# A change to a kernel

A Trainium2 kernel in raw Bass. Each change is traced through the code before it is run; then its result is given, and at the end why.

## The kernel

This version passes the check below. Parts that the changes do not touch are left out, as marked.

~~~python
import concourse.bass as bass
from concourse import mybir
from contextlib import ExitStack
def kernel_body(
    nc: bass.Bass,
    x: bass.AP,
    src: bass.AP,
    dst: bass.AP,
    edge_attr: bass.AP,
    edge_type: bass.AP,
    edge_weight: bass.AP,
    W1n: bass.AP,
    b1n: bass.AP,
    W2n: bass.AP,
    b2n: bass.AP,
    W1e: bass.AP,
    b1e: bass.AP,
    W2e: bass.AP,
    b2e: bass.AP,
    res_w: bass.AP,
    dp_scale: bass.AP,
    gamma: bass.AP,
# ... lines 23 to 27 left out
):
# ... lines 29 to 31 left out
    ALU = mybir.AluOpType
    ACT = mybir.ActivationFunctionType
    AX = mybir.AxisListType
    P = 128
    N, F = x.shape
    E, DE = edge_attr.shape
    R, B = w_comp.shape
    H = W1n.shape[1]
    SLOPE, EPS = 0.1, 1e-5
    assert F == 64 and H == P and DE * 4 == P and B == 4 and 2 * F == P
    NB = -(-N // P)
    PAIRS = NB // 2
    assert NB == 2 * PAIRS and PAIRS % 2 == 1
    J = 4
    ST = P * J
    FULL = E // ST
    TAIL_P = (E - FULL * ST) // J
    assert TAIL_P * J == E - FULL * ST and 0 < TAIL_P < P
    BODY = 10
    BODIES = FULL // BODY
    assert FULL == BODY * BODIES
    TILES = FULL + 1
    V = 2
    HALF = BODY // V
    TURN = 2 * HALF
    LAST = FULL // V
    LOOPS = LAST // TURN
    assert LAST * V == FULL and LAST == LOOPS * TURN + HALF and BODIES == 2 * LOOPS + 1
    CH, REST = 5, 3
    CHUNKS = (NB - REST) // CH + 1
    assert CH * (CHUNKS - 1) + REST == NB and REST <= CH and CH * F <= 512
    EARLY = 3
    MAIN_ROWS = (CHUNKS - 1) * CH * P
    LAST_P, LAST_R = divmod(N - MAIN_ROWS, REST)
    assert LAST_P < P and 0 < LAST_R and CHUNKS % 2 == 0
    RC = FULL // P
    R_REST = FULL - RC * P
    node_table = nc.dram_tensor("node_table", (NB * P, F), f32, kind="Internal").ap()
    rel_table = nc.dram_tensor("rel_table", (NB * P * R, F), f32, kind="Internal").ap()
    src_begin = src[0 : BODY * ST].rearrange("(s p j) -> p s j", p=P, j=J)
    weight_flat = edge_weight.rearrange("e o -> (e o)")
    attr_groups = edge_attr[0 : FULL * ST, :].rearrange("(g s p r) k -> g p s (r k)", s=HALF, p=P, r=V * J)
    attr_rest = edge_attr[FULL * ST : E, :].rearrange("(p j) k -> p (j k)", j=J)
    ctx = ExitStack()
    with ctx:
        def sb(name, shape, dt=f32):
            return ctx.enter_context(nc.sbuf_tensor(name, shape, dt))
        def pb(name, shape, dt=f32):
            return ctx.enter_context(nc.psum_tensor(name, shape, dt))
        def sem(name):
            return ctx.enter_context(nc.semaphore(name))
        x_sb = sb("x_sb", [P, NB, F])
        acc = sb("acc", [P, 2, (NB + 1) * P])
        work = sb("work", [P, NB * F])
# ... lines 86 to 100 left out
        assert at_w + 2 * CH <= NB * F - P
        DST, SRC, TYPE, WEIGHT = range(4)
        RCH = RC + 2
        raw_lists = acc[:, 1, 0 : 4 * RCH * ST].rearrange("p (n c e) -> p n c e", n=4, c=RCH)
        int_lists = acc[:, 1, 0 : 3 * RCH * ST].bitcast(i32).rearrange("p (n c e) -> p n c e", n=3, c=RCH)
        src_turned = acc[:, 1, 4 * RCH * ST : 4 * RCH * ST + TILES * J].bitcast(i32).rearrange("p (t j) -> p t j", j=J)
        at_terms = 4 * RCH * ST + TILES * J
        rel_terms = acc[0:F, 1, at_terms : at_terms + R * F].rearrange("p (r f) -> p r f", r=R)
        rel_rows = acc[:, 1, 0 : CH * R * F].rearrange("p (b q) -> p b q", b=CH)
        fresh = acc[:, 1, CH * R * F : CH * (R + 1) * F].rearrange("p (b f) -> p b f", b=CH)
        to_turn = acc[:, 1, CH * (R + 1) * F : CH * (R + 1) * F + CH * P]
        rows = sb("rows", [P, BODY, J, F])
        attr = sb("attr", [P, 2, HALF, V * J * DE])
        src_ix = sb("src_ix", [P, BODY, J], i32)
        rel = sb("rel", [P, TILES + 1, J])
        row_ix = sb("row_ix", [P, TILES, J], i32)
        enorm = sb("enorm", [P, TILES, J])
        x_pair = rows[:, 0, :, :].rearrange("p (k b) f -> p k (b f)", k=2)
        attrT = sb("attrT", [P, V * P])
        node_xT = [attrT[:, 0:P], rows[:, 1, 0:2, :].rearrange("p j f -> p (j f)")]
        low = sb("low", [P, 2, 2 * P])
        hid = sb("hid", [P, 2, 2 * P])
        low_pair = low[:, :, :].rearrange("p k n -> p (k n)")
        hid_pair = hid[:, :, :].rearrange("p k n -> p (k n)")
        rel_pairs = rel[:, :, :].rearrange("p (q t) j -> p q (t j)", t=V)
        ident = sb("ident", [P, P])
        fold = sb("fold", [P, F])
        iota_i = work_i[:, NB * F - P : NB * F]
# ... lines 129 to 170 left out
        var = norm_stats[:, 1, :]
        ps_T = pb("ps_T", [P, 512])
        ps_z = pb("ps_z", [P, 512])
        ps_o = [pb(f"ps_o{k}", [P, 512]) for k in range(2)]
# ... lines 175 to 178 left out
        iota_ps = ps_x[:, 2 * P : 3 * P]
        ps_xT = ps_T[:, V * P : (V + 1) * P]
        sums = [[[ps_agg0, ps_agg1], [ps_agg0, ps_agg1]], [[ps_agg0, ps_agg1], [ps_z, ps_T]]]
        ps_span = [ps_agg0, ps_agg1]
        ps_rel = [ps_fin, ps_agg0]
        centred = ps_fin[:, 0 : CH * F].rearrange("p (b f) -> p b f", f=F)
        inv_std = ps_fin[:, CH * F : CH * F + CH]
        node_z = [ps_z, ps_x]
        node_psT = [ps_T, ps_agg0]
        list_banks = [ps_o[0], ps_o[1], ps_z, ps_fin]
        s_hidden_const = sem("s_hidden_const")
# ... lines 190 to 229 left out
        s_out = sem("s_out")
        attr_loaded = [sem(f"attr_loaded{h}") for h in range(2)]
        src_first = sem("src_first")
        gathered = [[sem(f"gathered{l}_{u}") for u in range(BODY)] for l in range(2)]
        transposed = sem("transposed")
        attr_copied = sem("attr_copied")
        mm1_done = sem("mm1_done")
        low_ready = sem("low_ready")
        hid_ready = sem("hid_ready")
        mm2_done = sem("mm2_done")
        msg_ready = [[sem(f"msg_ready{l}_{v}") for v in range(V)] for l in range(2)]
        weights_staged = sem("weights_staged")
        rel_moved = [sem(f"rel_moved{l}") for l in range(2)]
        copies_begun = sem("copies_begun")
        norms_begun = sem("norms_begun")
        products_begun = sem("products_begun")
        loads_begun = sem("loads_begun")
        scattered = [[sem(f"scattered{l}_{v}") for v in range(V)] for l in range(2)]
        added = [[sem(f"added{l}_{v}") for v in range(V)] for l in range(2)]
        half_done = [sem(f"half_done{l}") for l in range(2)]
        x_onehot_ready = [sem(f"x_onehot_ready{l}") for l in range(2)]
        x_scattered = [sem(f"x_scattered{l}") for l in range(2)]
        x_added = [sem(f"x_added{l}") for l in range(2)]
        chunk_steps = sem("chunk_steps")
        var_ready = sem("var_ready")
        std_ready = sem("std_ready")
        root_tables = sem("root_tables")
        normed = [sem(f"normed{l}") for l in range(2)]
        fin_read = [sem(f"fin_read{l}") for l in range(2)]
        block_copied = [sem(f"block_copied{l}") for l in range(2)]
# ... lines 260 to 263 left out
        MM2_LEAD, SUM_LEAD, ADD_LEAD = 1, 2, [2, 3]
        def is_fixed(p):
            return isinstance(p, int)
        def pairs_of(halves):
            if is_fixed(halves) and halves >= BODIES:
                return LAST - HALF + EARLY if halves == BODIES else LAST + 1
            return halves * HALF
        def blocks_in(c):
            return REST if is_fixed(c) else CH
        def width(p):
            return 1 if is_fixed(p) and p == LAST else V
        def next_chunk(engine, done, limit, k, work_on):
            engine.reg_load(limit, final[0:1, bass.ds(k, 1)])
            with engine.If(engine.snap(done) < engine.snap(limit)):
                work_on(engine.snap(done, min_val=0, max_val=CHUNKS - 2))
                engine.reg_add(done, done, 1)
        def part_of_chunk(engine, done, limit, k, part, work_on):
            engine.reg_load(limit, final[0:1, bass.ds(k, 1)])
            with engine.If(engine.snap(done) < engine.snap(limit)):
                work_on(engine.snap(done, min_val=0, max_val=CHUNKS - 2), PARTS[part])
                if part == len(PARTS) - 1:
                    engine.reg_add(done, done, 1)
        def remaining_chunks(engine, done, limit, work_on):
            engine.reg_load(limit, final[0:1, BODIES + 1 : BODIES + 2])
            with engine.While(lambda: engine.snap(done) < engine.snap(limit)):
                work_on(engine.snap(done, min_val=0, max_val=CHUNKS - 2))
                engine.reg_add(done, done, 1)
            work_on(CHUNKS - 1)
        def along_partitions(a):
            return a.rearrange("(p o) -> p o", o=1)
        def to_all(a, n):
            return a.rearrange("(o f) -> o f", o=1).to_broadcast([P, n])
        HIDDEN_CONSTS = (
            (W1n_d[0:F, 0, :], W1n),
# ... lines 298 to 300 left out
        NODE_CONSTS = (
# ... lines 302 to 304 left out
        SCALE_CONSTS = (
# ... lines 306 to 309 left out
        EDGE_CONSTS = tuple(
            (W1e_d[(2 * pr + h) * DE : (2 * pr + h + 1) * DE, pr, h * F : h * F + F], W1e)
            for pr in range(2) for h in range(2)
        ) + (
# ... lines 314 to 316 left out
            (b1e_c[F:P, :], along_partitions(b1e)),
            (gamma_r[:], to_all(gamma, F)),
            (beta_r[:], to_all(beta, F)),
            (hbias_r[:], to_all(h_bias, F)),
            (basis[:], rel_basis.rearrange("b i o -> i b o")),
            (wcomp_r[:].rearrange("p r b -> p (r b)"), to_all(w_comp.rearrange("r b -> (r b)"), R * B)),
        )
        ZERO_PARTS = 12
        ZERO_PART = (NB + 1) * P // ZERO_PARTS
        ZERO_FIRST, CAST_FIRST, PARTS_AT, REL_W_FIRST = 2, 27, 12, 17
        SPANS_AT = (32, 33, 35, 36, 38, 39, 41, 42, 44, 45)
        NORM_AFTER = 1
        PARTS = ((0, 2), (2, 4), (4, CH))
        PART_AFTER = (2, 3, 4)
        FIRST = CH
        CUT = 6 * CH
        NODE_STORES = CHUNKS // 2 + 1
        TILE_GATHERS = 16 * J
        @block.sync
        def _(sp):
            x_main = x[0:MAIN_ROWS, :].rearrange("(c p b) f -> p c (b f)", p=P, b=CH)
            x_slots = x_sb[:, 0 : NB - REST, :].rearrange("p (c b) f -> p c (b f)", b=CH)
            in_first, in_main = FIRST // CH, CUT // CH
            sp.dma_start(x_slots[:, 0:in_first, :], x_main[:, 0:in_first, :]).then_inc(s_x_first, 16)
            sp.wait_ge(s_zero, 4)
# ... lines 342 to 351 left out
            ).then_inc(s_x_rest, 16)
            def load_list(n, a):
                o = raw_lists if n == WEIGHT else int_lists
                sp.dma_start(
                    o[:, n, 0:RC, :], a[0 : RC * P * ST].rearrange("(c p e) -> p c e", c=RC, p=P)
                ).then_inc(list_loaded[n], 16)
                sp.dma_start(
                    o[0:R_REST, n, RC, :], a[RC * P * ST : FULL * ST].rearrange("(p e) -> p e", e=ST)
                ).then_inc(list_loaded[n], 16)
                sp.dma_start(
                    o[0:1, n, RC + 1, 0 : TAIL_P * J], a[FULL * ST : E].rearrange("(o e) -> o e", o=1)
                ).then_inc(list_loaded[n], 16)
            def load_attr(h, g):
                sp.dma_start(attr[:, h, :, :], attr_groups[g]).then_inc(attr_loaded[h], 16)
            def load_attr_tail():
                sp.dma_start(attr[0:TAIL_P, 1, 0, 0 : J * DE], attr_rest).then_inc(attr_loaded[1], 16)
            done, limit = (sp.alloc_register(f"sp_{n}") for n in ("done", "limit"))
            rel_chunks = rel_table[0 : MAIN_ROWS * R].rearrange("(c p b r) f -> c p b (r f)", b=CH, p=P, r=R)
            rel_last = rel_table[MAIN_ROWS * R :].rearrange("(p b r) f -> p b (r f)", p=P, r=R)
            out_chunks = out[0:MAIN_ROWS, :].rearrange("(c p b) f -> c p b f", b=CH, p=P)
            def store_rel(c):
                parts = [(b, b + 1) for b in range(REST)] if is_fixed(c) else [(0, CH)]
                for lo, hi in parts:
                    sp.wait_ge(rel_staged, c * CH + hi)
                    sp.sem_inc(loads_begun, 1)
                    table = rel_last if is_fixed(c) else rel_chunks[c]
                    sp.dma_start(table[:, lo:hi, :], rel_rows[:, lo:hi, :]).then_inc(table2_ready, 16)
            def store_out(c):
                sp.wait_ge(normed[1], c + 1)
                if isinstance(c, int):
                    lo = c * CH
                    sp.dma_start(
                        out[MAIN_ROWS : N - LAST_R, :].rearrange("(p b) f -> p b f", b=REST), x_sb[0:LAST_P, lo:NB, :]
                    ).then_inc(s_out, 16)
                    sp.dma_start(
                        out[N - LAST_R : N, :].rearrange("(p b) f -> p b f", p=1),
                        x_sb[LAST_P : LAST_P + 1, lo : lo + LAST_R, :],
                    ).then_inc(s_out, 16)
                    return
                sp.dma_start(out_chunks[c], x_sb[:, bass.ds(c * CH, CH), :]).then_inc(s_out, 16)
            def layer0_loads():
                sp.reg_mov(done, 0)
                with sp.Fori(0, LOOPS - 1) as i:
                    for h in range(2):
                        sp.wait_ge(transposed, i * TURN + (h + 1) * HALF)
                        load_attr(h, i * 2 + (2 + h))
                        next_chunk(sp, done, limit, i * 2 + h, store_rel)
                sp.wait_ge(transposed, (BODIES - 2) * HALF)
                load_attr(0, BODIES - 1)
                next_chunk(sp, done, limit, BODIES - 3, store_rel)
                sp.wait_ge(transposed, (BODIES - 1) * HALF)
                load_attr_tail()
                next_chunk(sp, done, limit, BODIES - 2, store_rel)
            def layer1_stores():
                sp.reg_mov(done, 0)
                with sp.Fori(0, BODIES - 1) as i:
                    sp.wait_ge(added[1][1], i * HALF + (HALF + ADD_LEAD[1]))
                    next_chunk(sp, done, limit, i + 1, store_out)
            for o, a in SCALE_CONSTS:
                sp.dma_start(o, a).then_inc(s_scale_const, 16)
            for o, a in EDGE_CONSTS:
                sp.dma_start(o, a).then_inc(s_edge_const, 16)
            sp.dma_start(src_ix[:, :, :], src_begin).then_inc(src_first, 16)
            for h in range(2):
                load_attr(h, h)
            for n, a in enumerate((dst, src, edge_type, weight_flat)):
                load_list(n, a)
            sp.wait_ge(s_b2e, 1)
            for q in range(V * J):
                sp.dma_start(b2e_3[:, q * F : (q + 1) * F], b2e_parts[:, :, :]).then_inc(s_b2e3, 16)
            two = 2 * CH
            table_v = node_table[0 : MAIN_ROWS - CH * P, :].rearrange("(i c p b) f -> i p c (b f)", c=2, p=P, b=CH)
            with sp.Fori(0, CHUNKS // 2 - 1) as i:
                sp.wait_ge(node_out, i * CH + CH)
                sp.dma_start(
                    table_v[i], xt_all[:, bass.ds(i * two, two), :].rearrange("p (c b) f -> p c (b f)", c=2)
                ).then_inc(table_ready, 16)
# ... lines 429 to 443 left out
        def _(pool):
# ... lines 445 to 447 left out
            nc.gpsimd.memset(x_sb[:, NB - REST :, :], 0.0).then_inc(s_zero, 1)
            nc.gpsimd.memset(ident[:], 0.0).then_inc(s_pool, 1)
            nc.gpsimd.iota(iota_i, pattern=[[1, P]], base=0, channel_multiplier=0).then_inc(s_pool, 1)
            nc.gpsimd.memset(zero_c[:], 0.0).then_inc(s_pool, 1)
            pool.wait_ge(s_pool, 3)
            nc.gpsimd.affine_select(
                out=ident[:], in_=ident[:], compare_op=ALU.not_equal, fill=1.0, base=0,
                pattern=[[-1, P]], channel_multiplier=1,
            ).then_inc(s_pool, 1)
# ... lines 457 to 459 left out
            def stage(q):
                if q >= 2:
                    pool.wait_ge(node_T, q - 1)
                nc.gpsimd.tensor_copy(
                    x_pair[:, q % 2, :], x_sb[:, 2 * q : 2 * q + 2, :].rearrange("p b f -> p (b f)")
                ).then_inc(node_staged, 1)
            def zero(k):
                nc.gpsimd.memset(acc[:, 0, k * ZERO_PART : (k + 1) * ZERO_PART], 0.0).then_inc(acc_zeroed, 1)
            def cast(n, c):
                if c == 0:
                    pool.wait_ge(list_loaded[n], 16 * 3)
                rows_c, m = ((P, ST), (R_REST, ST), (1, TAIL_P * J))[max(0, c - RC + 1)]
                nc.gpsimd.tensor_copy(
                    raw_lists[0:rows_c, n, c, 0:m], int_lists[0:rows_c, n, c, 0:m]
                ).then_inc(dst_cast if n == DST else lists_cast, 1)
# ... lines 475 to 486 left out
            def gather(l, t):
# ... lines 488 to 490 left out
                else:
                    lists = src_ix if t < BODY else src_turned
                if l == 0 and t == 0:
                    pool.wait_ge(src_first, 16)
                if l == 0 and t == BODY:
                    pool.wait_ge(list_taken, 5)
                if t >= BODY:
                    pool.wait_ge(msg_ready[l][t % V], (t - BODY) // V + 1 + MSG_LEAD)
                n = P if t < FULL else TAIL_P
                for j in range(J):
                    nc.gpsimd.indirect_dma_start(
# ... lines 502 to 512 left out
        def _(act):
# ... lines 514 to 520 left out
            def node_copy(q, k):
                act.wait_ge(node_T, q + 1)
                nc.scalar.copy(node_xT[k], node_psT[k][:, 0:P]).then_inc(node_copied, 1)
            def node_lower(q, k):
                act.wait_ge(node_mm1, q + 1)
                nc.scalar.activation(
                    low[:, k, :], node_z[k][:, 0 : 2 * P], ACT.Identity, bias=b1n_low[:], scale=SLOPE
                ).then_inc(node_low, 1)
# ... lines 529 to 537 left out
            node_lower(PAIRS - 1, 0)
            act.wait_ge(s_edge_const, 16 * len(EDGE_CONSTS))
            nc.scalar.mul(b1e_low[:], b1e_c[:], SLOPE).then_inc(s_setup, 1)
            act.wait_ge(s_setup, 2)
            lead = act.alloc_register("act_lead")
            def count(p):
                return lead
            def edge_copy(p):
                w = width(p) * P
                act.wait_ge(transposed, p + 1 if is_fixed(p) else count(p))
                if width(p) == V:
                    nc.scalar.copy(
                        attrT[:, :].rearrange("k (t q c) -> k c t q", t=V, c=V),
                        ps_T[:, 0:w].rearrange("k (c t q) -> k c t q", t=V, c=V),
                    ).then_inc(attr_copied, 1)
                else:
                    nc.scalar.copy(attrT[:, 0:w], ps_T[:, 0:w]).then_inc(attr_copied, 1)
            def edge_lower(p):
                act.wait_ge(mm1_done, p + 1 + MM1_LEAD if is_fixed(p) else count(p))
                nc.scalar.activation(
                    low_pair, ps_z[:, :], ACT.Identity, bias=b1e_low[:], scale=SLOPE
                ).then_inc(low_ready, 1)
            def step(p):
                if not is_fixed(p):
                    edge_lower(p)
                    edge_copy(p)
                    act.reg_add(lead, lead, 1)
                    return
                if p + 2 <= LAST:
                    edge_lower(p + 2)
                if p + 3 <= LAST:
                    edge_copy(p + 3)
            def stage_weights(k, h, n):
                nc.scalar.copy(
                    ps_o[h][:, 0 : n * J],
                    enorm[:, bass.ds(k * BODY, n), :].rearrange("p t j -> p (t j)"),
                ).then_inc(weights_staged, 1)
            copied, rooted, limit = (act.alloc_register(f"act_{n}") for n in ("copied", "rooted", "limit"))
            tabled = act.alloc_register("act_tabled")
            def root(count, n):
                act.wait_ge(var_ready, count)
                of_blocks = var[:, 0:n]
                nc.scalar.activation(of_blocks, of_blocks, ACT.Sqrt, bias=eps_c[:], scale=1.0 / F).then_inc(std_ready, 1)
            def copy_blocks(l, c, halves):
                if isinstance(c, int):
                    return
                act.wait_ge(half_done[l], halves)
                act.wait_ge(added[l][1], pairs_of(halves) + ADD_LEAD[1])
                act.wait_ge(block_turned[l], c * CH + 1)
                nc.scalar.copy(
                    to_turn.rearrange("k (b p) -> k b p", b=CH),
                    acc[:, 0, bass.ds(c * (CH * P), CH * P)].rearrange("k (p b) -> k b p", b=CH),
                ).then_inc(block_copied[l], 1)
            def copy0(c, halves):
                copy_blocks(0, c, halves)
                if isinstance(c, int):
                    act.wait_ge(block_turned[0], c * CH + (REST + 1))
                else:
                    act.wait_ge(block_copied[0], c + 1)
                act.sem_inc(root_tables, 1)
                n = (REST + 1 if is_fixed(c) else CH) * P
                nc.scalar.copy(
                    acc[:, 0, bass.ds(c * (CH * P), n)], zero_c[:].to_broadcast([P, n])
                ).then_inc(chunk_zeroed, 1)
            def roots0(c):
                for norm in range(2):
                    root(c * 2 + (norm + 1), blocks_in(c))
            def finish1(c, halves):
                copy_blocks(1, c, halves)
                root(c + (2 * CHUNKS + 1), blocks_in(c))
            def rel_copies(c, part=None):
                lo, hi = part or (0, blocks_in(c))
                if lo == 0:
# ... lines 611 to 613 left out
                    act.wait_ge(table2_ready, c * 16)
                    act.sem_inc(copies_begun, 1)
                def turned(b):
                    act.wait_ge(x_turned, c * CH + (b + 1))
                    nc.scalar.copy(xT[:, b % 2, :], ps_xT[0:F, :]).then_inc(xT_ready, 1)
# ... lines 619 to 624 left out
            def finish0(c):
                copy0(c, BODIES + 1)
                roots0(c)
                rel_copies(c)
            act.wait_ge(s_pads, 2)
            for n, o in ((SRC, src_turned), (WEIGHT, enorm)):
                for c, bank in enumerate(list_banks):
# ... lines 632 to 634 left out
                    nc.scalar.copy(o[:, c * P : c * P + t, :], turned[:, 0:t, :]).then_inc(list_taken, 1)
                nc.scalar.copy(o[0:TAIL_P, FULL, :], turned[0:TAIL_P, t, :]).then_inc(list_taken, 1)
            act.reg_mov(tabled, 0)
            act.reg_mov(copied, 0)
# ... lines 639 to 646 left out
            def half_of_layer0(k, pairs):
                for u, p in enumerate(pairs):
                    step(p)
                    if u == NORM_AFTER:
                        next_chunk(act, rooted, limit, k, roots0)
                    if u in PART_AFTER:
                        part_of_chunk(act, tabled, limit, k, PART_AFTER.index(u), rel_copies)
# ... lines 654 to 674 left out
            def half_of_layer1(i, h):
                act.wait_ge(msg_ready[1][1], i * TURN + ((h + 1) * HALF + MSG_LEAD))
                k = i * 2 + (2 + h)
                stage_weights(k, h, 1 if is_fixed(k) and k == BODIES else BODY)
                next_chunk(act, copied, limit, i * 2 + (h + 1), lambda c: finish1(c, i * 2 + (h + 1)))
# ... lines 680 to 687 left out
        def _(dve):
            steps = [0]
            def link(ins):
                steps[0] += 1
                ins.then_inc(s_dve, 1)
                dve.wait_ge(s_dve, steps[0])
# ... lines 694 to 698 left out
            def node_hidden(q, k):
                dve.wait_ge(node_low, q + 1)
                nc.vector.scalar_tensor_tensor(
                    hid[:, k, :], node_z[k][:, 0 : 2 * P], b1n_c[:], low[:, k, :], ALU.add, ALU.max
                ).then_inc(node_hid, 1)
            def node_store(q, k):
                dve.wait_ge(node_mm2, q + 1)
                nc.vector.tensor_tensor(
                    xt_all[:, bass.ds(q * 2, 2), :],
                    ps_o[k][:, 0 : 2 * F].rearrange("p (b f) -> p b f", b=2),
                    b2n_r[:].rearrange("p (o f) -> p o f", o=1).to_broadcast([P, 2, F]),
                    ALU.add,
                ).then_inc(node_out, 1)
            def take_part(t):
                link(nc.vector.tensor_copy(b2e_parts[:, t, :], (b2e_res if t else b2e_f)[:]))
                if t == 2:
                    dve.sem_inc(s_b2e, 1)
            def take_rest(t):
                link(nc.vector.tensor_copy(b2e_up[:], b2e_parts[:, t, :]))
                link(nc.vector.tensor_tensor(b2e_res[:], (b2e_res if t else b2e_f)[:], b2e_up[:], ALU.subtract))
            def rel_term(b):
                if b == 0:
                    dve.wait_ge(s_edge_const, 16 * len(EDGE_CONSTS))
                link(nc.vector.tensor_tensor(
                    rel_terms if b else rel_w[:],
                    basis[:, b : b + 1, :].to_broadcast([F, R, F]),
                    wcomp_r[0:F, :, b : b + 1].to_broadcast([F, R, F]),
                    ALU.mult))
            def rel_add(b):
                link(nc.vector.tensor_tensor(rel_w[:], rel_w[:], rel_terms, ALU.add))
                if b == B - 1:
                    dve.sem_inc(rel_w_ready, 1)
            def span(v, c):
                if v == 0 and c == 0:
                    dve.wait_ge(dst_cast, RCH)
                rows_c, m = ((P, ST), (R_REST, ST), (1, TAIL_P * J))[max(0, c - RC + 1)]
                link(nc.vector.tensor_reduce(
                    spans[0:rows_c, c, v : v + 1], raw_lists[0:rows_c, DST, c, 0:m], axis=AX.X, op=(ALU.min, ALU.max)[v]))
# ... lines 737 to 776 left out
            def relative(o, turned, t, n):
                rows_p = o.shape[0]
                return nc.vector.tensor_tensor(
                    o, turned,
                    base[0:rows_p, t : t + n].rearrange("p (t o) -> p t o", o=1).to_broadcast([rows_p, n, J]),
                    ALU.subtract,
                )
# ... lines 784 to 817 left out
            def row_of(o, sources, types):
                return nc.vector.scalar_tensor_tensor(o, sources, float(R), types, ALU.mult, ALU.add)
# ... lines 820 to 835 left out
            def count(p, ahead, offset):
                return p + 1 + ahead + offset if is_fixed(p) else lead
            def span_of(p, r):
                dve.reg_load(
                    [further[r]] + window[r][0 : width(p)],
                    control[0:1, bass.ds(p, 1), 0 : 1 + width(p)].rearrange("p o v -> p (o v)"),
                )
            def one_hot(o, r, q):
                return nc.vector.tensor_tensor(
                    o,
                    iota_ps.rearrange("p (o n) -> p o n", o=1).to_broadcast([P, q, P]),
                    r.rearrange("p (j o) -> p j o", o=1).to_broadcast([P, q, P]),
                    ALU.is_equal,
                )
            def add_window(first, bank, at):
                for g in range(2):
                    f = slice(g * F, (g + 1) * F)
                    a = acc[f, 0, bass.ds(first, P)]
                    last = nc.vector.tensor_tensor(a, a, bank[f, at + g * P : at + (g + 1) * P], ALU.add)
                return last
            def window_of(r, t):
                return dve.snap(window[r][t], min_val=0, max_val=NB * P)
            def add_sums(l, p, u, v):
                dve.wait_ge(scattered[l][v], count(p, 0, SUM_LEAD))
                add_window(window_of(u % 2, v), sums[l][u % 2][v], 0).then_inc(added[l][v], 1)
# ... lines 861 to 885 left out
            def main_one_hot(p, r):
                q = width(p) * J
                of_pair = rel_pairs[:, bass.ds(p, 1), 0:q].rearrange("p o j -> p (o j)")
                one_hot(onehot[:, r, 0:q, :], of_pair, q)
            def edge_hidden(p):
                dve.wait_ge(low_ready, count(p, 0, 0))
                nc.vector.scalar_tensor_tensor(
                    hid_pair, ps_z[:, :], b1e_c[:], low_pair, ALU.add, ALU.max
                ).then_inc(hid_ready, 1)
# ... lines 895 to 927 left out
            def over_features(ap, n):
                return ap[:, 0:n].rearrange("p (b o) -> p b o", o=1).to_broadcast([P, n, F])
            def over_blocks(ap, n):
                return ap.rearrange("p (o f) -> p o f", o=1).to_broadcast([P, n, F])
            def in_chunk(c, l):
                taken = [0]
                def link_c(ins):
                    taken[0] += 1
                    ins.then_inc(chunk_steps, 1)
                    first = c * STEPS0 if l == 0 else c * STEPS1 + CHUNKS * STEPS0
                    dve.wait_ge(chunk_steps, first + taken[0])
                return link_c, taken
# ... lines 940 to 983 left out
            def last_step(l):
                dve.wait_ge(added[l][1], LAST + ADD_LEAD[1])
                add_sums(l, LAST, HALF, 0)
                dve.wait_ge(added[l][0], LAST + 1 + ADD_LEAD[0])
                dve.sem_inc(added[l][1], 1)
                extras(l, LAST, HALF % 2)
                dve.sem_inc(half_done[l], 1)
# ... lines 991 to 1021 left out
            def half(l, k, h, first, finish_chunk):
                for u in range(HALF):
                    (step0, step1)[l](first + u, h * HALF + u)
                    if u == NORM_AFTER:
                        next_chunk(dve, done, limit, k, finish_chunk)
                dve.sem_inc(half_done[l], 1)
            def layer(l, finish_chunk):
# ... lines 1029 to 1041 left out
                for u in range(HALF):
# ... lines 1043 to 1045 left out
                    if u == EARLY - 1:
                        dve.sem_inc(half_done[l], 1)
                        next_chunk(dve, done, limit, BODIES, finish_chunk)
                last_step(l)
# ... lines 1050 to 1055 left out
            layer(1, finish1)
        @block.tensor
        def _(pe):
            pe.wait_ge(s_pool, 5)
            def node_transpose(q, k):
                pe.wait_ge(node_staged, q + 1)
                nc.tensor.transpose(node_psT[k][:, 0:P], x_pair[:, k, :], ident[:]).then_inc(node_T, 1)
            def node_first(q, k):
                pe.wait_ge(node_copied, q + 1)
                for b in range(2):
                    last = nc.tensor.matmul(
                        node_z[k][:, b * P : (b + 1) * P], W1n_d[:, b, :], node_xT[k], start=True, stop=True
                    )
                last.then_inc(node_mm1, 1)
            def node_second(q, k):
                pe.wait_ge(node_hid, q + 1)
                for b in range(2):
                    last = nc.tensor.matmul(
                        ps_o[k][:, b * F : (b + 1) * F], hid[:, k, b * P : (b + 1) * P], W2n_s[:],
                        start=True, stop=True,
                    )
                last.then_inc(node_mm2, 1)
# ... lines 1078 to 1094 left out
            for v in range(2):
                for c in range(RCH):
                    rows_c = (P, R_REST, 1)[max(0, c - RC + 1)]
                    at = FULL if c == RCH - 1 else c * P
                    last = nc.tensor.matmul(
                        ps_span[v][:, at : at + rows_c],
                        spans[0:rows_c, c, v : v + 1].to_broadcast([rows_c, P]),
                        ident[0:rows_c, 0:rows_c], start=True, stop=True,
                    )
            last.then_inc(s_bcast, 1)
            def turn(n, c):
                bank, rows_c = list_banks[min(c, RC)], (P, R_REST, 1)[max(0, c - RC + 1)]
                m, at = (TAIL_P, R_REST) if c == RCH - 1 else (P, 0)
                by_column = raw_lists[0:rows_c, n, c, :].rearrange("p (e j) -> p e j", j=J)
                for j in range(J):
                    last = nc.tensor.transpose(
                        bank[0:m, j * P + at : j * P + at + rows_c], by_column[:, 0:m, j], ident[0:rows_c, 0:rows_c])
                return last
            def bank_free(n, c):
                if n == SRC:
                    pe.wait_ge(rel_taken, c + 1)
                elif n == TYPE:
                    pe.wait_ge(list_taken, c + 1 if c < RC else 5)
                elif n == WEIGHT:
                    pe.wait_ge(row_taken, c + 1)
            pe.wait_ge(node_out, PAIRS)
            for n in (DST, SRC, TYPE, WEIGHT):
                if n == WEIGHT:
                    pe.wait_ge(list_loaded[WEIGHT], 16 * 3)
                elif n != DST:
                    pe.wait_ge(lists_cast, RCH * n)
                for c in range(RC):
                    bank_free(n, c)
                    turn(n, c).then_inc(list_turned, 1)
                bank_free(n, RC)
                turn(n, RC)
                turn(n, RC + 1).then_inc(list_turned, 1)
            further, left, x_done, lead = (pe.alloc_register(f"pe_{n}") for n in ("further", "left", "x_done", "lead"))
            def count(p, offset):
                return p + 1 + offset if is_fixed(p) else lead
            def attr_transpose(p, u, turns):
                if u % HALF == 0:
                    pe.wait_ge(attr_loaded[u // HALF % 2], (turns + 1) * 16)
                for t in range(width(p)):
                    last = nc.tensor.transpose(
                        ps_T[:, t * P : (t + 1) * P], attr[:, u // HALF % 2, u % HALF, t * P : (t + 1) * P], ident[:])
                last.then_inc(transposed, 1)
            def edge_first(p):
                w = width(p) * P
                pe.wait_ge(attr_copied, count(p, 0))
                for pr in range(2):
                    last = nc.tensor.matmul(
                        ps_z[:, pr * V * P : pr * V * P + w], W1e_d[:, pr, :], attrT[:, 0:w], start=True, stop=True
                    )
                last.then_inc(mm1_done, 1)
            def edge_second(p, u):
                w, bank = width(p), ps_o[u % 2]
                pe.wait_ge(hid_ready, count(p, HID_LEAD))
                nc.tensor.matmul(
                    bank[:, 0 : w * J * F], ones_3[:], b2e_3[:, 0 : w * J * F], start=True, stop=False,
                    skip_group_check=True,
                )
                for t in range(w):
                    for pr in range(2):
                        at, z = (t * 2 + pr) * P, (pr * V + t) * P
                        last = nc.tensor.matmul(
                            bank[:, at : at + P], hid_pair[:, z : z + P], W2e_d[:],
                            start=False, stop=(t == w - 1 and pr == 1), skip_group_check=True,
                        )
                last.then_inc(mm2_done, 1)
            def sum_by_target(data, hot, bank):
                for jj in range(2):
                    last = nc.tensor.matmul(
                        bank[:, 0 : 2 * P], data[:, 2 * jj : 2 * jj + 2, :], hot[:, 2 * jj : 2 * jj + 2, :],
                        start=(jj == 0), stop=(jj == 1),
                    )
                return last
            def scatter(l, p, r):
                pe.reg_load(further, control[0:1, bass.ds(p, 1), 0:1].rearrange("p o v -> p (o v)"))
                for t in range(width(p)):
                    pe.wait_ge(msg_ready[l][t], count(p, MSG_LEAD))
                    of_tile = slice(t * J, (t + 1) * J)
                    sum_by_target(msg[:, r, of_tile, :], onehot[:, r, of_tile, :], sums[l][r][t]).then_inc(
                        scattered[l][t], 1)
                with pe.While(lambda: pe.snap(further) > 0):
                    pe.reg_load(left, control[0:1, bass.ds(p, 1), 3:4].rearrange("p o v -> p (o v)"))
                    pe.reg_sub(further, further, left)
                    for t in range(width(p)):
                        if t:
                            pe.reg_mov(left, further)
# ... lines 1185 to 1192 left out
            def step0(p, u, i):
                scatter(0, p, u % 2)
                if not is_fixed(p) or p + 2 <= LAST:
                    edge_second(p + 2, u)
                if not is_fixed(p) or p + 3 <= LAST:
                    edge_first(p + 3)
                if not is_fixed(p) or p + 4 <= LAST:
                    attr_transpose(p + 4, (u + 4) % TURN, i + (u + 4) // TURN)
                if not is_fixed(p):
                    pe.reg_add(lead, lead, 1)
            done, limit, tabled = (pe.alloc_register(f"pe_{n}") for n in ("done", "limit", "tabled"))
            def finish(l, c):
# ... lines 1205 to 1210 left out
                for b in range(blocks_in(c)):
                    if isinstance(c, int):
                        block = acc[:, 0, MAIN_ROWS : MAIN_ROWS + REST * P].rearrange("k (p b) -> k b p", b=REST)[:, b, :]
                    else:
                        block = to_turn[:, b * P : (b + 1) * P]
                    nc.tensor.matmul(
                        ps_fin[:, b * F : (b + 1) * F], block, fold[:], start=True, stop=True,
                    ).then_inc(block_turned[l], 1)
            def finish0(c):
                finish(0, c)
            def finish1(c):
                finish(1, c)
            def rel_products(c, pairs, part=None):
                lo, hi = part or (0, blocks_in(c))
                pe.wait_ge(added[0][0], pairs + ADD_LEAD[0])
                pe.wait_ge(normed[0], c + 1)
                pe.sem_inc(products_begun, 1)
                def turned(b):
                    nc.tensor.matmul(
                        ps_xT[0:F, :], fresh[:, b, :], ident[:], start=True, stop=True,
                    ).then_inc(x_turned, 1)
# ... lines 1232 to 1242 left out
            def finish_whole0(c):
                finish0(c)
                rel_products(c, LAST + 1)
# ... lines 1246 to 1266 left out
            def half0(k, h, i, first):
                for u in range(HALF):
                    step0(first + u, h * HALF + u, i)
                    if u in PART_AFTER:
                        part_of_chunk(
                            pe, tabled, limit, k, PART_AFTER.index(u), lambda c, part: rel_products(c, first + (u + 1), part))
# ... lines 1273 to 1291 left out
            def half1(h, first):
                for u in range(HALF):
                    scatter(1, first + u, (h * HALF + u) % 2)
                    if not is_fixed(first):
                        pe.reg_add(lead, lead, 1)
                    if is_fixed(first) and u == EARLY - 1:
                        next_chunk(pe, done, limit, BODIES, finish1)
# ... lines 1299 to 1305 left out
_INS = ['x', 'src', 'dst', 'edge_attr_32', 'edge_type_8', 'edge_weight1', 'L0_gnn_W1n', 'L0_gnn_b1n', 'L0_gnn_W2n',
        'L0_gnn_b2n', 'L0_gnn_W1e', 'L0_gnn_b1e', 'L0_gnn_W2e', 'L0_gnn_b2e', 'L0_gnn_res_w', 'L0_gnn_dp_scale',
        'L0_gnn_gamma', 'L0_gnn_beta', 'L1_gnn_weight', 'L1_gnn_w_comp', 'L1_gnn_h_bias']
_OUTS = [((12500, 64), 'float32')]
def kernel(**inputs):
# ... lines 1311 to 1316 left out
    for name in _INS:
        a = _np.ascontiguousarray(inputs[name])
        arrays[f"in_{name}_dram"] = a
        args.append(nc.dram_tensor(f"in_{name}_dram", a.shape, _mybir.dt.from_np(a.dtype), kind="ExternalInput").ap())
    for i, (shape, dtype) in enumerate(_OUTS):
        dt = _mybir.dt.from_np(_np.dtype(dtype))
        args.append(nc.dram_tensor(f"out_{i}_dram", shape, dt, kind="ExternalOutput").ap())
# ... lines 1324 to 1328 left out
~~~

## The check

Each version is built for the chip and then run in the instruction-level simulator with its race detector on. The run must end, and the outputs must be finite and agree with the reference within bounds. A version can fail by a data race, a semaphore race, a deadlock, NaN or inf, wrong values, a read of memory that it has not written, or a refusal by the build. The simulator fills memory that was never written with NaN and refuses most reads of bytes that still belong to an earlier tile.

## Change 1, to the kernel above

~~~diff
--- before.py
+++ after.py
@@ -70,7 +70,11 @@
     rel_table = nc.dram_tensor("rel_table", (NB * P * R, F), f32, kind="Internal").ap()
     src_begin = src[0 : BODY * ST].rearrange("(s p j) -> p s j", p=P, j=J)
     weight_flat = edge_weight.rearrange("e o -> (e o)")
-    attr_groups = edge_attr[0 : FULL * ST, :].rearrange("(g s p r) k -> g p s (r k)", s=HALF, p=P, r=V * J)
+    QUADS, QH = HALF, P // 2
+    attr_turns = edge_attr[0 : LOOPS * TURN * V * ST, :].rearrange("(i s p r) k -> i p s (r k)", s=QUADS, p=P, r=2 * V * J)
+    attr_end = edge_attr[LOOPS * TURN * V * ST : FULL * ST, :]
+    attr_quads = attr_end[0 : 4 * V * ST, :].rearrange("(s p r) k -> p s (r k)", s=2, p=P)
+    attr_pair = attr_end[4 * V * ST :, :].rearrange("(p r) k -> p (r k)", p=QH)
     attr_rest = edge_attr[FULL * ST : E, :].rearrange("(p j) k -> p (j k)", j=J)
     ctx = ExitStack()
     with ctx:
@@ -110,7 +114,7 @@
         fresh = acc[:, 1, CH * R * F : CH * (R + 1) * F].rearrange("p (b f) -> p b f", b=CH)
         to_turn = acc[:, 1, CH * (R + 1) * F : CH * (R + 1) * F + CH * P]
         rows = sb("rows", [P, BODY, J, F])
-        attr = sb("attr", [P, 2, HALF, V * J * DE])
+        attr = sb("attr", [P, QUADS, 2 * V * J * DE])
         src_ix = sb("src_ix", [P, BODY, J], i32)
         rel = sb("rel", [P, TILES + 1, J])
         row_ix = sb("row_ix", [P, TILES, J], i32)
@@ -326,6 +330,7 @@
         ZERO_FIRST, CAST_FIRST, PARTS_AT, REL_W_FIRST = 2, 27, 12, 17
         SPANS_AT = (32, 33, 35, 36, 38, 39, 41, 42, 44, 45)
         NORM_AFTER = 1
+        FIRST_QUADS = 3
         PARTS = ((0, 2), (2, 4), (4, CH))
         PART_AFTER = (2, 3, 4)
         FIRST = CH
@@ -361,10 +366,14 @@
                 sp.dma_start(
                     o[0:1, n, RC + 1, 0 : TAIL_P * J], a[FULL * ST : E].rearrange("(o e) -> o e", o=1)
                 ).then_inc(list_loaded[n], 16)
-            def load_attr(h, g):
-                sp.dma_start(attr[:, h, :, :], attr_groups[g]).then_inc(attr_loaded[h], 16)
+            def load_attr(h, i):
+                quads = (slice(0, FIRST_QUADS), slice(FIRST_QUADS, QUADS))[h]
+                sp.dma_start(attr[:, quads, :], attr_turns[i][:, quads, :]).then_inc(attr_loaded[h], 16)
+            def load_attr_end():
+                sp.dma_start(attr[:, 0:2, :], attr_quads).then_inc(attr_loaded[0], 16)
+                sp.dma_start(attr[0:QH, 2, :], attr_pair).then_inc(attr_loaded[1], 16)
             def load_attr_tail():
-                sp.dma_start(attr[0:TAIL_P, 1, 0, 0 : J * DE], attr_rest).then_inc(attr_loaded[1], 16)
+                sp.dma_start(attr[0:TAIL_P, FIRST_QUADS, 0 : J * DE], attr_rest).then_inc(attr_loaded[1], 16)
             done, limit = (sp.alloc_register(f"sp_{n}") for n in ("done", "limit"))
             rel_chunks = rel_table[0 : MAIN_ROWS * R].rearrange("(c p b r) f -> c p b (r f)", b=CH, p=P, r=R)
             rel_last = rel_table[MAIN_ROWS * R :].rearrange("(p b r) f -> p b (r f)", p=P, r=R)
@@ -391,15 +400,16 @@
                 sp.dma_start(out_chunks[c], x_sb[:, bass.ds(c * CH, CH), :]).then_inc(s_out, 16)
             def layer0_loads():
                 sp.reg_mov(done, 0)
+                freed = (2 * FIRST_QUADS, TURN)
                 with sp.Fori(0, LOOPS - 1) as i:
                     for h in range(2):
-                        sp.wait_ge(transposed, i * TURN + (h + 1) * HALF)
-                        load_attr(h, i * 2 + (2 + h))
+                        sp.wait_ge(transposed, i * TURN + freed[h])
+                        load_attr(h, i + 1)
                         next_chunk(sp, done, limit, i * 2 + h, store_rel)
-                sp.wait_ge(transposed, (BODIES - 2) * HALF)
-                load_attr(0, BODIES - 1)
+                sp.wait_ge(transposed, (LOOPS - 1) * TURN + freed[0])
+                load_attr_end()
                 next_chunk(sp, done, limit, BODIES - 3, store_rel)
-                sp.wait_ge(transposed, (BODIES - 1) * HALF)
+                sp.wait_ge(transposed, LOOPS * TURN)
                 load_attr_tail()
                 next_chunk(sp, done, limit, BODIES - 2, store_rel)
             def layer1_stores():
@@ -413,7 +423,7 @@
                 sp.dma_start(o, a).then_inc(s_edge_const, 16)
             sp.dma_start(src_ix[:, :, :], src_begin).then_inc(src_first, 16)
             for h in range(2):
-                load_attr(h, h)
+                load_attr(h, 0)
             for n, a in enumerate((dst, src, edge_type, weight_flat)):
                 load_list(n, a)
             sp.wait_ge(s_b2e, 1)
@@ -547,8 +557,8 @@
                 act.wait_ge(transposed, p + 1 if is_fixed(p) else count(p))
                 if width(p) == V:
                     nc.scalar.copy(
-                        attrT[:, :].rearrange("k (t q c) -> k c t q", t=V, c=V),
-                        ps_T[:, 0:w].rearrange("k (c t q) -> k c t q", t=V, c=V),
+                        attrT[:, :].rearrange("k (t q c) -> k c t q", t=V, c=2 * V),
+                        ps_T[:, 0:w].rearrange("k (c t q) -> k c t q", t=V, c=2 * V),
                     ).then_inc(attr_copied, 1)
                 else:
                     nc.scalar.copy(attrT[:, 0:w], ps_T[:, 0:w]).then_inc(attr_copied, 1)
@@ -1133,11 +1143,19 @@
             def count(p, offset):
                 return p + 1 + offset if is_fixed(p) else lead
             def attr_transpose(p, u, turns):
-                if u % HALF == 0:
-                    pe.wait_ge(attr_loaded[u // HALF % 2], (turns + 1) * 16)
-                for t in range(width(p)):
+                if is_fixed(p) and p == LAST:
+                    nc.tensor.transpose(ps_T[:, 0:P], attr[:, FIRST_QUADS, 0:P], ident[:]).then_inc(transposed, 1)
+                    return
+                if u == 0:
+                    pe.wait_ge(attr_loaded[0], (turns + 1) * 16)
+                elif is_fixed(p) and p == LAST - 1:
+                    pe.wait_ge(attr_loaded[1], (LOOPS + 2) * 16)
+                elif u == 2 * FIRST_QUADS:
+                    pe.wait_ge(attr_loaded[1], (turns + 1) * 16)
+                of_pair = slice(u % 2 * QH, (u % 2 + 1) * QH)
+                for g in range(2 * V):
                     last = nc.tensor.transpose(
-                        ps_T[:, t * P : (t + 1) * P], attr[:, u // HALF % 2, u % HALF, t * P : (t + 1) * P], ident[:])
+                        ps_T[:, g * QH : (g + 1) * QH], attr[of_pair, u // 2, g * P : (g + 1) * P], ident[of_pair, of_pair])
                 last.then_inc(transposed, 1)
             def edge_first(p):
                 w = width(p) * P
~~~

### Trace

1. The hunks in order.
 - Views: `attr_groups` becomes `attr_turns` (turns of 5 quads, 16 edges per partition), `attr_quads`, `attr_pair`. `QUADS`=5, `QH`=64.
 - `attr` buffer: `[P, 2, 5, 256]` becomes `[P, 5, 512]`.
 - `FIRST_QUADS = 3`.
 - `load_attr(h, i)` fills quads 0..2 on `attr_loaded[0]` or 3..4 on `attr_loaded[1]`. `load_attr_end` uses both semaphores. The tail goes to quad 3.
 - `layer0_loads`: `transposed` thresholds 6 and 10 within a turn.
 - Initial loads: turn 0, both parts.
 - `edge_copy`: permutation with c=4.
 - `attr_transpose`: four 64-partition transposes into `ps_T`, with changed waits.

2. Sizes. `E` is not printed, so LOOPS=L is kept, with LAST = 10L+5 and BODIES = 2L+1. For E=200000 the numbers would be FULL=390, L=19, LAST=195, TAIL_P=80, and they serve as the example. The buffer stays at 2560 fp32 per partition, 10240 bytes, so SBUF does not grow. `attr_turns` has L groups, 0..18. `attr_end` has 10·512 = 5120 edges: 4096 for `attr_quads` and 1024 = 64·16 for `attr_pair`. Shapes divide exactly.

3. Does the permutation still deliver edges in tile order? In a pair, local partition p' holds edges 16p'+4g+j. Transpose g writes `ps_T` column 64g+p'. The copy reads column 64c+32t+q (q is 0..31) and writes attrT column 128t+4q+c. The edge there is 16(32t+q)+4c+j = 512t+4(4q+c)+j, which is tile t, partition 4q+c, slot j. The old layout gave tile t, partition 2q+c, slot j with the same rule of 4 edges per partition. Values agree. A point check: p'=33, g=2 is edge 536; t=1,q=1,c=2 gives column 134, tile 1 partition 6, 512+24=536.

4. Is the transpose operand legal? For odd u, `attr[64:128, ...]` is [64,128] and `ident[64:128,64:128]` is a 64×64 identity block. Output is [128,64] starting at partition 0. Both SBUF operands start at partition 64, which the Trainium skill's TensorE page allows as a row tile start. fp32 output is 256 columns altogether, inside one bank.

5. Row tiles 0 and 64 now both write bank `ps_T`, and the PSUM page warns that different row tiles may not write one bank at once. Are two such writes ever in flight together? The four of one pair share a row tile. In `step0`, `edge_first(p + 3)` waits on `attr_copied` for pair p+3 before `attr_transpose(p + 4)`. That copy waited on `transposed` for pair p+3, so the previous row tile's writes are finished. The `ps_xT` matmuls use all 128 rows and share no separate row tile with these. The same wait covers write-after-read on `ps_T`.

6. Are overwritten quads free? For trip i, h=0: `transposed >= 10i+6` means pairs 10i..10i+5, which are quads 0..2, are read. For h=1: 10i+10 covers quads 3 and 4. End load: (L-1)·10+6 = 186 frees quads 0, 1 and 2. Tail: `transposed >= 190` frees quad 3. First trip i=0 uses 6 and 10, middle trip i=9 uses 96 and 100, last trip i=17 uses 176 and 180. Data overwrite is ordered.

7. Is there a deadlock at `(LOOPS + 2) * 16`? The increments on `attr_loaded[1]` are turn loads 0..18 (19), the end pair (20th) and the tail (21st), total 21·16=336. Pair 194 waits for 336 and is issued in step 190. The tail load needs `transposed >= 190`, reached in step 186, and the store for half 36 before it concerns work of pairs 180..184. The reader is later than all of these. The partly omitted `step0` and `rel_copies` callers give no printed cycle. Pair 195 reads quad 3 after the same wait. Stale rows above TAIL_P are previously loaded data, not unwritten bytes.

8. Does each intermediate wait identify its load? `attr_loaded[0]`: u=0 of turn T waits 16(T+1). The next increment is issued only after `transposed` 10T+6, which includes pair 10T, so that wait has passed. This holds for turn 18 too: the end load on `attr_loaded[0]` comes after 186, and pair 180 had waited for 19·16.

9. The same question for `attr_loaded[1]`. In the loop, load T+1 is issued after `transposed >= 10T+10`, which includes pair 10T+6, whose branch `elif u == 2 * FIRST_QUADS` waited for 16(T+1). Closed for the loop, T up to 17.
 At the end it differs:
 - Load for turn 18 (the 19th on this semaphore) is issued by SP after `transposed >= 180`.
 - SP then runs `sp.wait_ge(transposed, (LOOPS - 1) * TURN + freed[0])`, 186.
 - `load_attr_end` then issues `sp.dma_start(attr[0:QH, 2, :], attr_pair).then_inc(attr_loaded[1], 16)`, the 20th.
 - The PE consumer of the 19th is pair 186 (u=6, turns=18), waiting for 19·16=304.
 `transposed` = 186 means pairs 0..185 only. Pairs 180..185 are in quads 0..2 and waited solely on `attr_loaded[0]`.

10. Could something else order the 19th load's completion before the 20th's issue? SP itself never waits on `attr_loaded`. `next_chunk(..., store_rel)` waits on `rel_staged`, unrelated to quads 3 and 4. PE's last earlier wait on `attr_loaded[1]` was pair 176, value 18·16=288. Both DMAs leave the SP queue, but the Trainium skill's DMA page says completion is not FIFO per issuing engine, and that with two DMAs in flight on one semaphore a threshold can pass before the first has landed. So from 288, part of the 19th's sixteen and part of the 20th's can make 304. PE would then transpose quad 3 while some of turn 18's rows are still missing. The old code issued each new load of `attr_loaded[h]` only after a pair that had waited for the previous one, so this gap is new.

11. Does the 20th and 21st pair share the defect? Nobody waits for 320. The only remaining wait is 336, the full total, so either order of completion is fine.

12. Weighing. The layout, capacity, operand legality, overwrites and absence of a hang all close. The open fault is the 304 wait of pair 186, which increments of both the turn-18 load and the end-pair load can meet. The missing order is structural, so a race detector should report it as a semaphore race even if timing lets the 19th land first. The stale read of quad 3 is its possible consequence, on some schedules only. The forecast is a semaphore race on `attr_loaded[1]`.

Verdict before the run: it fails with a semaphore race (chance of passing: 12 in 100).

### Result

The version failed with a semaphore race.

~~~text
SemaphoreRace: PE (I-18120) waits for semaphore $146 attr_loaded1 >= 304, which can be met by SP (I-184) (incremented it to 304) and also by SP (I-218) (incremented it to 320): on hardware the wait may pass after either.
~~~

## Trying a fix

Step 9 found it: SP (I-184) is the turn-18 load reaching 304, SP (I-218) the `attr_pair` load reaching 320, both on `attr_loaded[1]`. The later load must follow pair 186's wait; issuing it after `transposed >= LOOPS * TURN` supplies that without altering any count.

~~~diff
--- before.py
+++ after.py
@@ -372,6 +372,6 @@
             def load_attr_end():
                 sp.dma_start(attr[:, 0:2, :], attr_quads).then_inc(attr_loaded[0], 16)
+            def load_attr_tail():
                 sp.dma_start(attr[0:QH, 2, :], attr_pair).then_inc(attr_loaded[1], 16)
-            def load_attr_tail():
                 sp.dma_start(attr[0:TAIL_P, FIRST_QUADS, 0 : J * DE], attr_rest).then_inc(attr_loaded[1], 16)
             done, limit = (sp.alloc_register(f"sp_{n}") for n in ("done", "limit"))
~~~

With `transposed >= 190` reached, pair 186 has already passed its wait for 304, so the 320 increment is ordered after it. Pair 194 still waits for the full 336, which covers pair and tail loads in either order. Quad 2 is free since 186, and the tail already had this issue point, so no cycle is added. The remaining risk is a value or layout fault in the transposes that the race hid; step 3's arithmetic speaks against it. Chance of passing: 88 in 100.

The patched version passed the check.

The pass confirms that the reported race is gone. The patch cures the fault: the `attr_pair` load now follows a count that includes pair 186. That load now waits for 190 instead of 186 and comes behind one more `next_chunk(sp, done, limit, BODIES - 3, store_rel)`. Following pair 186's wait is one sound order and not the only one: an order after the turn-18 load's full count on `attr_loaded[1]` would also have been enough. The new layout and transposes passed only together, and the patched version was not run on a chip. No other printed load on `attr_loaded` needs the same repair.

## Why change 1 failed

An increment that a wait did not count is safe when it is ordered after the wait, or after the increments that the wait counted. The message applies that rule, and the Trainium skill's DMA page supports it: two DMAs in flight on one semaphore can fill a count together before the first has landed. A chip could therefore transpose quad 3 with old rows from the previous turn (not run). Before change 1, the tail's release count included pair 185, which had waited for the load before the tail on `attr_loaded[1]`.

The trace in hindsight. The forecast was right, by the right cause; steps 9 and 10 decided it.

Step 7 has a false detail: "The tail load needs `transposed >= 190`, reached in step 186". Count 190 needs pair 189, which `attr_transpose(p + 4)` issues in step 185; step 186 issues pair 190. The no-hang conclusion survives.

Step 2 took E = 200000 as an example; 304 as the last turn's value fits 19 turns. Step 7 leaned partly on left-out callers. The failing run left the layout and hang arguments of steps 3 and 7 untested. The patched version keeps those lines except the place where `attr_pair` is loaded, and passes with pair 194's wait for 336 unchanged.

To carry over. When a buffer's loads are re-split and an extra load joins an existing semaphore, find any wait that stops at the previous load's full count. While it stays on that semaphore and the wait keeps its count, the extra load must be ordered after that wait, for example by a release count that includes its consumer, or after the increments that the wait counts; freeing the destination bytes alone does not give either order.
